# A change to a kernel

A Trainium2 kernel in raw Bass. Each change is traced through the code before it is run; then its result is given, and at the end why.

## The inputs

From the reference program:

~~~python
kernel_name = 'mk_gnn_ffn_d2_gnn_r8_45d8c4'
~~~

The reference program's inputs, by name, type and shape:

~~~text
x: float32 [6250, 256]
src: int32 [100000]
dst: int32 [100000]
edge_type_8: int32 [100000]
L0_gnn_W: float32 [8, 256, 256]
L0_gnn_attn_src: float32 [8, 32]
L0_gnn_attn_dst: float32 [8, 32]
L0_ffn_router_w: float32 [32, 256]
L0_ffn_router_b: float32 [32]
L0_ffn_W1: float32 [32, 256, 64]
L0_ffn_b1: float32 [32, 64]
L0_ffn_W2: float32 [32, 64, 256]
L0_ffn_b2: float32 [32, 256]
L1_gnn_weight: float32 [256, 256]
L1_gnn_attn_l: float32 [4, 64]
L1_gnn_attn_r: float32 [4, 64]
L1_ffn_Wr: float32 [256, 8]
L1_ffn_br: float32 [8]
L1_ffn_ln_g: float32 [8, 256]
L1_ffn_ln_b: float32 [8, 256]
L1_ffn_W1: float32 [8, 256, 1024]
L1_ffn_b1: float32 [8, 1024]
L1_ffn_W2: float32 [8, 1024, 256]
L1_ffn_b2: float32 [8, 256]
~~~

## The kernel

This version passes the check below. Parts that the changes do not touch are left out, as marked.

~~~python
import concourse.bass as bass
from concourse import mybir
from contextlib import ExitStack
F32 = mybir.dt.float32
I32 = mybir.dt.int32
F16 = mybir.dt.float16
BF16 = mybir.dt.bfloat16
ALU = mybir.AluOpType
ACT = mybir.ActivationFunctionType
AX = mybir.AxisListType
P = 128
N = 6250
D = 256
DC = D // P
# ... lines 15 to 19 left out
CE = E // C
# ... lines 21 to 23 left out
E1, F1 = 8, 1024
# ... lines 25 to 29 left out
BM = 5
# ... lines 31 to 34 left out
        self.eng, self.sem, self.n = eng, sem, 0
# ... lines 36 to 39 left out
class Count:
    def __init__(self, stage, name, ahead):
        self.sem, self.ahead = stage.sem(name), ahead
    def start(self, eng):
        eng.sem_inc(self.sem, self.ahead)
    def done(self, eng, t):
        eng.wait_ge(self.sem, t + 1 + self.ahead)
    def slot(self, eng, t):
        eng.wait_ge(self.sem, t + 1)
class Landed:
    def __init__(self, stage, name, slots, dmas=1):
        self.sems, self.step = [stage.sem(f"{name}{u}") for u in range(slots)], 16 * dmas
    def start(self, eng):
        for sem in self.sems:
            eng.sem_inc(sem, self.step)
    def slot(self, eng, i, u):
        eng.wait_ge(self.sems[u], (i + 1) * self.step)
    def all(self, eng, n):
        for u, sem in enumerate(self.sems):
# ... lines 59 to 73 left out
    def sem(self, name):
        self.sems.append(self.nc.alloc_semaphore(f"{self.name}_{name}"))
        return self.sems[-1]
    def block(self):
        return self.ctx.enter_context(self.nc.Block())
def col(ap, start, size=1):
    out = ap[:, start:start + size] if isinstance(start, int) else ap[:, bass.ds(start, size)]
    if size == 1 and len(ap.shape) > 2:
        names = " ".join("abcd"[: len(ap.shape) - 2])
        out = out.rearrange(f"p o {names} -> p (o {names})")
    return out
# ... lines 85 to 87 left out
def rows(ap, start, size):
    return ap[start:start + size, :] if isinstance(start, int) else ap[bass.ds(start, size), :]
# ... lines 90 to 95 left out
def turns(eng, n, unroll, body):
    with eng.Fori(0, n // unroll) as i:
        for u in range(unroll):
            body(i, u)
    for u in range(n % unroll):
        body(n // unroll, u)
# ... lines 102 to 109 left out
class Norm:
# ... lines 111 to 129 left out
    def statistics(self, v, ch):
# ... lines 131 to 134 left out
        v.sem_inc(self.var_ok, 1)
# ... lines 136 to 142 left out
    def normalise(self, v, t, u):
        self.t_ps.slot(v, t)
        self.nc.vector.tensor_scalar(self.xn[:, u, :], col(self.k.x, t), col(self.mean, t), col(self.rstd, t),
                                     ALU.subtract, ALU.mult).then_inc(self.xn_ok.sem, 1)
    def transpose(self, pe, t, u):
        self.xn_ok.done(pe, t)
        self.t_ok.slot(pe, t)
# ... lines 150 to 170 left out
    def keep(self, act, t, u, used):
        self.t_ps.done(act, t)
        used.slot(act, t)
        self.nc.scalar.activation(self.xT[:, u, :], self.banks[u][:, 0:D], ACT.Copy).then_inc(self.t_ok.sem, 1)
def moments(nc, ch, me, ve, mo, vo, mean, var, tmp):
    ch.link(nc.vector.tensor_tensor(tmp, me, mo, ALU.add))
    ch.link(nc.vector.tensor_scalar(mean, tmp, 0.5, None, ALU.mult))
    ch.link(nc.vector.tensor_tensor(tmp, me, mo, ALU.subtract))
# ... lines 179 to 188 left out
def prepare(nc, a, k):
    with Stage(nc, "prep") as s:
# ... lines 191 to 204 left out
        cleared, edges, weights = (s.sem(n) for n in ("cleared", "edges_loaded", "weights_loaded"))
# ... lines 206 to 222 left out
        def _(sp):
# ... lines 224 to 228 left out
            sp.dma_start(wn[:, :, :, :], a["L0_gnn_W"].rearrange("r (c p) f -> p r c f", p=P)).then_inc(weights, 16)
            with nc.allow_non_contiguous_dma(reason="short vectors onto partitions"):
                for j, name in enumerate(("L0_gnn_attn_src", "L0_gnn_attn_dst")):
                    for h in range(H0):
                        p0 = h * HD0 % P
                        sp.dma_start(ablk[p0:p0 + HD0, h * HD0 // P, j * H0 + h:j * H0 + h + 1],
                                     a[name][h:h + 1, :].rearrange("a b -> b a")).then_inc(weights, 16)
# ... lines 236 to 239 left out
            def store(t, u):
                sc_ok.done(sp, t)
                sp.dma_start(rows(k.src_tab.rearrange("(n r) h -> n (r h)", r=R), t * P, P), scores[:, u, :]).then_inc(stored.sems[u], 16)
# ... lines 243 to 256 left out
        def _(v):
# ... lines 258 to 265 left out
            v.sem_inc(consts, 1)
# ... lines 267 to 272 left out
            v.sem_inc(edges_f, 1)
# ... lines 274 to 302 left out
            def evacuate(i, u):
                sc_ps.done(v, i * 2 + u)
                stored.slot(v, i, u)
# ... lines 306 to 309 left out
        def _(pe):
# ... lines 311 to 319 left out
            pe.wait_ge(weights, 16 * 17)
# ... lines 321 to 340 left out
            def product(t, u):
                norm.t_ok.done(pe, t)
                sc_ok.slot(pe, t)
# ... lines 344 to 349 left out
def list_items(nc, a, k):
    with Stage(nc, "items") as s:
# ... lines 352 to 354 left out
        n_of, before, junk = s.sb("blocks_of_tile", [P, Q]), s.sb("items_before", [P, Q]), s.sb("junk", [P, Q])
# ... lines 356 to 360 left out
        loaded, iotas, dve, done, st = (s.sem(n) for n in ("span_loaded", "iotas", "dve", "result_ready", "tables_moved"))
# ... lines 362 to 379 left out
        def _(v):
# ... lines 381 to 385 left out
            ch.link(nc.vector.tensor_tensor(n_of[:, :], span[:, 1, :], span[:, 0, :], ALU.subtract))
            ch.link(nc.vector.tensor_scalar(n_of[:, :], n_of[:, :], 1.0, None, ALU.add))
            ch.link(nc.vector.tensor_tensor_scan(before[:, :], n_of[:, :], n_of[:, :], 0.0, ALU.add, ALU.bypass))
            ch.link(nc.vector.tensor_tensor(before[:, :], before[:, :], n_of[:, :], ALU.subtract))
# ... lines 390 to 394 left out
            ch.link(nc.vector.tensor_tensor(got[:, 0, :], item[:, :], got[:, 1, :], ALU.subtract))
# ... lines 396 to 399 left out
            v.sem_inc(done, 1)
            v.wait_ge(st, 48)
            ch.link(nc.vector.tensor_copy(k.item_i[:, :, :], item_f[:, :, :]))
def edge_scores(nc, a, k):
    with Stage(nc, "score") as s:
# ... lines 405 to 408 left out
        ids = s.sb("rows", [P, 2, C], I32)
# ... lines 410 to 412 left out
        kept_r, part = s.sb("kept_relation", [P, BM, R * H0]), s.sb("dst_part", [P, BM, H0])
# ... lines 414 to 427 left out
        def _(pool):
            nc.gpsimd.memset(zero[:, :], 0.0).then_inc(zero_ok, 1)
            def body(t, u):
                pool.wait_ge(ids_ok, t + 1)
                pool.sem_inc(begun, 1)
# ... lines 433 to 437 left out
        def _(v):
# ... lines 439 to 443 left out
            v.sem_inc(ident_ok, 1)
# ... lines 445 to 452 left out
            def items(t):
                for j in range(4):
# ... lines 455 to 464 left out
                    turned.slot(v, tn * 4 + jn)
                    hots = [one_hot(tn, jn, 0, z[len(z) - mn])]
                    selected.done(v, t * 4 + j)
                    added.slot(v, t * STEPS + BATCH[j] + 2 * STEPS - 1)
                    nc.vector.reduce_sum(part[:, 0:m, :], kept_r[:, 0:m, :].rearrange("p u (r h) -> p u h r", h=H0), AX.X).then_inc(part_ok, 1)
                    for w in range(max(m, mn)):
# ... lines 471 to 476 left out
                        if w < m:
                            added.slot(v, t * STEPS + BATCH[j] + w + 2 * STEPS - 1)
                            to = k.w[:, bass.ds(z[w] * H0, H0)]
                            nc.vector.tensor_tensor(to, to, part[:, w, :], ALU.add).then_inc(added.sem, 1)
            def source(i, u):
                t = i * 2 + u
                v.wait_ge(gathered[u], (i + 1) * C * 16)
                added.slot(v, t * STEPS + UG + 2 * STEPS - 1)
# ... lines 485 to 511 left out
            added.slot(v, NT * STEPS + 2 * STEPS - 1)
# ... lines 513 to 516 left out
        def _(pe):
            for n in (norm.t_ps, products, turned, picked):
                n.start(pe)
            pe.sem_inc(h_ps, 2)
            pe.wait_ge(ident_ok, 1)
            def body(t, u):
# ... lines 523 to 526 left out
                for j in range(4):
                    n = t * 4 + j
                    hot_ok.done(pe, n)
                    hotT_ok.slot(pe, n)
# ... lines 531 to 539 left out
                    selected.slot(pe, n)
# ... lines 541 to 544 left out
                pe.sem_inc(products.sem, 1)
# ... lines 546 to 555 left out
        def _(act):
            norm.t_ok.start(act)
            act.sem_inc(h_ok, 2)
            hotT_ok.start(act)
            def body(i, u):
                t = i * 2 + u
                norm.keep(act, t, u, products)
                stored.slot(act, i, u)
                for j in range(4):
                    n, m = t * 4 + j, BATCH[j + 1] - BATCH[j]
                    turned.done(act, n)
                    picked.slot(act, n)
# ... lines 568 to 570 left out
            turns(act, NT, 2, body)
# ... lines 572 to 576 left out
        def _(sp):
# ... lines 578 to 581 left out
            def body(t, u):
                for tab, m in k.sorted:
                    sp.dma_start(rows(tab, t * m * P, m * P).rearrange("(m p) f -> p m f", p=P),
                                 zero[:, :].rearrange("p (o f) -> p o f", o=1).broadcast_to([P, m, D])).then_inc(zeroed, 16)
                sp.wait_ge(h_ok, 2 + 4 * t + 4)
                sp.dma_start(rows(k.h_tab.rearrange("(n r) o -> n (r o)", r=R), t * P, P), hb[:, u, :]).then_inc(stored.sems[u], 16)
# ... lines 588 to 591 left out
def edge_weights(nc, a, k):
    with Stage(nc, "weight") as s:
# ... lines 594 to 598 left out
        PIECES = [(n * 12 * P, min((n + 1) * 12 * P if n < 3 else CE, CE)) for n in range(4)]
        ends = s.sb("ends", [P, 4])
        row = s.sb("rows", [1, 4, H0 * C])
# ... lines 602 to 609 left out
        def _(pool):
# ... lines 611 to 615 left out
            for c0, c1 in PIECES:
                nc.gpsimd.tensor_scalar(last_seg[:, c0:c1], d[:, c0:c1], ends[:, 3:4], carry_c[:, 1:2], ALU.is_equal, ALU.mult).then_inc(last_ok, 1)
        @block.vector
        def _(v):
# ... lines 620 to 628 left out
            v.sem_inc(ends_ok, 1)
# ... lines 630 to 642 left out
            v.sem_inc(carry_ok, 1)
            v.wait_ge(carry_ps, 1)
            ch.link(nc.vector.tensor_copy(carry_c[:, :], bank[1][:, 0:2]))
            v.sem_inc(carry_in, 1)
            for n, (c0, c1) in enumerate(PIECES):
# ... lines 648 to 654 left out
                nc.vector.tensor_tensor(seg[:, c0:c1], k.score[:, c0:c1], seg[:, c0:c1], ALU.subtract).then_inc(diff_ok, 1)
            v.wait_ge(diff_ok, len(PIECES))
# ... lines 657 to 664 left out
        def _(act):
            for n, (c0, c1) in enumerate(PIECES):
# ... lines 667 to 669 left out
        def _(pe):
# ... lines 671 to 678 left out
            for n in range(-(-NT // 4)):
                pe.wait_ge(exp_ok, min(n // 3, len(PIECES) - 1) + 1)
# ... lines 681 to 686 left out
def registers(nc, eng, ap, top):
    return nc.values_load_multi_w_load_instructions(ap, engines=(eng,), min_val=0, max_val=top,
                                                    skip_runtime_bounds_check_because="the tables are built on the chip, within the bound")[1]
def aggregate(nc, a, k):
    with Stage(nc, "sum") as s:
# ... lines 692 to 694 left out
        ids = s.sb("rows", [P, U], I32)
# ... lines 696 to 705 left out
        def _(pool):
            nc.gpsimd.memset(acc[:, :, :], 0.0).then_inc(cleared, 1)
            with pool.Fori(0, ITEMS // U) as i:
                for u in range(U):
                    if u % 4 == 0:
                        pool.wait_ge(ids_ok, i * U + u + 4)
                        pool.sem_inc(begun, 1)
                    nc.gpsimd.indirect_dma_start(got[:, u, :], None, k.h_tab, bass.IndirectOffsetOnAxis(ids[:, u:u + 1], 0)).then_inc(arrived[u], 16)
            def onto_nodes(t, u):
                pool.wait_ge(mean_ok, t + 1)
                pool.sem_inc(begun, 1)
# ... lines 717 to 719 left out
        def _(act):
            with act.Fori(0, ITEMS // U) as i:
                z = registers(nc, mybir.EngineType.Activation, k.item_i[0:1, 0, bass.ds(i * U, U)], NT * C - 1)
                for q in range(0, U, 4):
                    n = i * U + q
                    used.slot(act, n + 3)
# ... lines 726 to 736 left out
                    summed.slot(act, n + 3)
                    nc.scalar.activation(hot[:, q:q + 4, :], far[:, q:q + 4, :], ACT.Relu, scale=-1.0, bias=k.ones[:, 0:1]).then_inc(hot_ok, 4)
        @block.vector
        def _(v):
# ... lines 741 to 744 left out
            def add(n, u, b):
                summed.done(v, n)
                added.slot(v, n)
# ... lines 748 to 751 left out
            def round_(i, peeled):
                z = registers(nc, mybir.EngineType.DVE, k.item_i[0:1, 0, bass.ds(i * U, U)] if not peeled else k.item_i[0:1, 0, 0:U], NT * C - 1)
                b = blocks(0, U - LAG) if peeled else blocks(i * U - LAG, U)
                for u in range(U):
                    w = k.w[:, bass.ds(z[u] * H0, H0)]
                    v.wait_ge(arrived[u], (i + 1) * 16)
                    summed.slot(v, i * U + u)
# ... lines 759 to 763 left out
                    elif u >= LAG:
# ... lines 765 to 800 left out
class Route:
    def __init__(self, nc, s, k, experts, top, spare=0, step=P):
# ... lines 803 to 806 left out
        self.expert = s.sb("expert", [1, self.tiles], I32)
# ... lines 808 to 843 left out
    def vector(self, v, ch):
# ... lines 845 to 852 left out
        v.sem_inc(self.picked, 1)
# ... lines 854 to 867 left out
        ch.link(nc.vector.tensor_tensor(self.start_row[:, :], self.start_row[:, :], self.count[:, :], ALU.subtract))
        ch.link(nc.vector.tensor_tensor(self.running[:, :, :], self.running[:, :, :], self.total[:, :, :], ALU.subtract))
# ... lines 870 to 883 left out
        ch.link(nc.vector.tensor_copy(self.expert[:, :], self.expert_f[:, :]))
# ... lines 885 to 893 left out
def moe0(nc, a, k):
    with Stage(nc, "moe0") as s:
        bank = s.banks()
        norm = Norm(nc, s, k, bank[0:2])
        route = Route(nc, s, k, E0, 1)
        route.work_in(s, bank)
        T = route.tiles
# ... lines 901 to 904 left out
        ids = s.sb("rows", [P, 4], I32)
        xi, xT = s.sb("tile", [P, 4, D]), s.sb("tile_T", [P, 4, D])
# ... lines 907 to 913 left out
        tile_in = [s.sem(f"tile_loaded{u}") for u in range(4)]
        out_ok = Landed(s, "y_written", 4)
        x_ps, x_ok, h_ps, h_ok, ht_ps, ht_ok, y_ps, y_add, y_ok = (Count(s, n, 4) for n in (
# ... lines 917 to 919 left out
        def _(pool):
            route.pool()
            def scatter(i, u):
# ... lines 923 to 925 left out
                pool.sem_inc(begun, 1)
                nc.gpsimd.indirect_dma_start(k.xs0, bass.IndirectOffsetOnAxis(ids[0:m, u:u + 1], 0), xi[0:m, u, :], None).then_inc(scattered[u], 16)
# ... lines 928 to 930 left out
            def load(i, u):
                x_ps.slot(pool, i * 4 + u)
                pool.dma_start(xi[:, u, :], rows(k.xs0, (i * 4 + u) * P, P)).then_inc(tile_in[u], 16)
            turns(pool, T + 4, 4, load)
            pool.wait_ge(all_out, 1)
            def gather(i, u):
# ... lines 937 to 939 left out
                pool.sem_inc(begun, 1)
# ... lines 941 to 943 left out
        def _(sp):
# ... lines 945 to 953 left out
            def save(i, u):
                y_ok.done(sp, i * 4 + u)
                sp.dma_start(rows(k.ys0, (i * 4 + u) * P, P), y[:, u, :]).then_inc(out_ok.sems[u], 16)
            turns(sp, T, 4, save)
            out_ok.all(sp, T)
            sp.sem_inc(all_out, 1)
        @block.scalar
        def _(act):
# ... lines 962 to 966 left out
            def columns(t, u):
                x_ps.done(act, t)
# ... lines 969 to 981 left out
        def _(v):
# ... lines 983 to 989 left out
            def logits(i, u):
                lg_ps.done(v, i * 2 + u)
                nc.vector.tensor_tensor(col(route.logits, i * 2 + u), bank[2 + u][:, 0:E0], rb[:, :], ALU.add).then_inc(lg_ok.sem, 1)
            norm.lead(v, lambda t, u: norm.normalise(v, t, u), logits)
            lg_ok.done(v, NT - 1)
            route.vector(v, ch)
            v.sem_inc(route_ok, 1)
            def send(i, u):
# ... lines 998 to 1000 left out
                nc.vector.tensor_scalar(xi[:, u, :], col(k.x, t), col(norm.mean, t), col(norm.rstd, t), ALU.subtract, ALU.mult)
                nc.vector.tensor_copy(ids[:, u:u + 1], col(route.place[0], t)).then_inc(row_ok, 1)
# ... lines 1003 to 1006 left out
            with v.Fori(0, T // 4) as i:
                e = registers(nc, mybir.EngineType.DVE, route.expert[0:1, bass.ds(i * 4, 4)], E0 - 1)
# ... lines 1009 to 1011 left out
                for u in range(4):
                    y_ps.done(v, i * 4 + u)
                    out_ok.slot(v, i, u)
# ... lines 1015 to 1017 left out
            def address(i, u):
                nc.vector.tensor_copy(ids[:, u:u + 1], col(route.place[0], i * 4 + u)).then_inc(row_ok, 1)
# ... lines 1020 to 1043 left out
        def _(pe):
# ... lines 1045 to 1051 left out
            def product(t, u):
                norm.t_ok.done(pe, t)
                lg_ok.slot(pe, t)
# ... lines 1055 to 1058 left out
            route.tensor(pe)
            pe.wait_ge(route_ok, 1)
            pe.wait_ge(loaded, 5 * 16)
            for n in (x_ps, h_ps, ht_ps, y_ps):
                n.start(pe)
            def turn(i, u):
                pe.wait_ge(tile_in[u], (i + 1) * 16)
                for c in range(DC):
                    last = nc.tensor.transpose(bank[2 * u + 1][:, D + c * P:D + (c + 1) * P], xi[:, u, c * P:(c + 1) * P], k.ident[:, :])
                last.then_inc(x_ps.sem, 1)
            for u in range(4):
                turn(0, u)
            with pe.Fori(0, T // 4) as i:
                e = registers(nc, mybir.EngineType.PE, route.expert[0:1, bass.ds(i * 4, 4)], E0 - 1)
# ... lines 1073 to 1078 left out
                for u in range(4):
                    y_add.slot(pe, i * 4 + u)
# ... lines 1081 to 1088 left out
def attend1(nc, a, k):
    with Stage(nc, "gnn1") as s:
# ... lines 1091 to 1096 left out
        ids = s.sb("rows", [P, 2, 2, 4], I32)
# ... lines 1098 to 1109 left out
        def _(pool):
            nc.gpsimd.memset(ablk[:, :, :], 0.0).then_inc(cleared, 1)
            pool.wait_ge(tables, 1)
            def gather(n, p, m):
                pool.wait_ge(ids_ok, n + 1)
                pool.sem_inc(begun, 1)
# ... lines 1116 to 1121 left out
        def _(sp):
# ... lines 1123 to 1131 left out
            def save(t, u):
                g_ok.done(sp, t)
                sp.dma_start(rows(k.g_tab, t * P, P), g[:, u, :]).then_inc(stored.sems[u], 16)
                sp.dma_start(rows(k.l_tab, t * P, P), g[:, u, D + H1:W]).then_inc(stored.sems[u], 16)
            tiles(sp, NT, 2, save)
            stored.all(sp, NT)
            sp.sem_inc(tables, 1)
        @block.scalar
        def _(act):
            norm.root(act)
            g_ok.start(act)
            def emit(i, u):
                xt_ps.done(act, i * 2 + u)
                stored.slot(act, i, u)
# ... lines 1146 to 1158 left out
        def _(v):
# ... lines 1160 to 1170 left out
            def attend(i, p, m):
# ... lines 1172 to 1178 left out
                nc.vector.tensor_tensor(a4, a4, b(mx[:, 0:m], H1), ALU.subtract).then_inc(al_ok, 1)
# ... lines 1180 to 1211 left out
        def _(pe):
# ... lines 1213 to 1226 left out
            def product(t, u):
                norm.t_ok.done(pe, t)
                g_ok.slot(pe, t)
# ... lines 1230 to 1233 left out
B1 = 2 * P
SPARE = 2 + route_tiles(E1, 2, B1) % 2
T1 = route_tiles(E1, 2, B1) + route_tiles(E1, 2, B1) % 2
MC = F1 // P
XS, WS, HS = 64.0, 256.0, 64.0
def route1(nc, a, k):
    with Stage(nc, "route1") as s:
        bank = s.banks()
        norm = Norm(nc, s, k, bank[0:2])
        route = k.route1
        route.work_in(s, bank)
        wr, br = s.sb("router", [P, DC, E1]), s.sb("router_bias", [P, E1])
        st2, mean2, rstd2, var2, sd2, tmp2 = s.sb("stats2", [P, NT, 6]), *(s.sb(n, [P, NT]) for n in ("mean2", "rstd2", "var2", "sd2", "tmp2"))
        ids, out = s.sb("rows", [P, 4, 2], I32), s.sb("out", [P, 4, D])
# ... lines 1248 to 1255 left out
        def _(pool):
            route.pool()
            def scatter(i, u):
# ... lines 1259 to 1261 left out
                pool.sem_inc(begun, 1)
                for j in range(2):
                    nc.gpsimd.indirect_dma_start(k.xs1, bass.IndirectOffsetOnAxis(ids[0:m, u, j:j + 1], 0), out[0:m, u, :], None).then_inc(scattered[u], 16)
# ... lines 1265 to 1268 left out
        def _(sp):
            sp.dma_start(wr[:, :, :], a["L1_ffn_Wr"].rearrange("(c p) e -> p c e", p=P)).then_inc(loaded, 16)
            sp.dma_start(br[:, :], a["L1_ffn_br"].rearrange("(o e) -> o e", o=1).broadcast_to([P, E1])).then_inc(loaded, 16)
# ... lines 1272 to 1275 left out
            norm.root(act)
            tiles(act, NT, 2, lambda t, u: norm.keep(act, t, u, lg_ps))
            act.wait_ge(var2_ok, 1)
            nc.scalar.activation(sd2[:, :], var2[:, :], ACT.Sqrt).then_inc(sd2_ok, 1)
            act.wait_ge(diff_ok, 1)
            nc.scalar.activation(k.share[1][:, :], k.share[1][:, :], ACT.Exp).then_inc(share_ok, 1)
        @block.vector
        def _(v):
            ch = Chain(v, norm.dve)
            norm.statistics(v, ch)
            v.wait_ge(loaded, 32)
            lg_ok.start(v)
            def logits(i, u):
                lg_ps.done(v, i * 2 + u)
                nc.vector.tensor_tensor(col(route.logits, i * 2 + u), bank[2 + u][:, 0:E1], br[:, :], ALU.add).then_inc(lg_ok.sem, 1)
            def normalise(t, u):
                norm.normalise(v, t, u)
                norm.xn_ok.done(v, t)
                nc.vector.bn_stats(col(st2, t), norm.xn[:, u, :]).then_inc(mid_ok, 1)
            norm.lead(v, normalise, logits)
            lg_ok.done(v, NT - 1)
            v.wait_ge(mid_ok, NT)
            me, ve, mo, vo = (st2[:, :, i] for i in (1, 2, 4, 5))
            tmp, var, mean = tmp2[:, :], var2[:, :], mean2[:, :]
            moments(nc, ch, me, ve, mo, vo, mean, var, tmp)
            v.sem_inc(var2_ok, 1)
            v.wait_ge(sd2_ok, 1)
            rsqrt_newton(nc, ch, rstd2[:, :], tmp, var, sd2[:, :])
            route.vector(v, ch)
            ch.link(nc.vector.tensor_tensor(k.share[1][:, :], route.best[1][:, :], route.best[0][:, :], ALU.subtract))
            v.sem_inc(diff_ok, 1)
            v.wait_ge(share_ok, 1)
            ch.link(nc.vector.tensor_scalar(k.share[0][:, :], k.share[1][:, :], 1.0, None, ALU.add))
            ch.link(nc.vector.reciprocal(k.share[0][:, :], k.share[0][:, :]))
            ch.link(nc.vector.tensor_tensor(k.share[1][:, :], k.share[1][:, :], k.share[0][:, :], ALU.mult))
            c0 = NT
            def send(i, u):
                t = i * 4 + u
                if not isinstance(i, int) or i:
                    v.wait_ge(scattered[u], i * 32)
                nc.vector.tensor_scalar(mid[:, u, :], col(k.x, t), col(norm.mean, t), col(norm.rstd, t), ALU.subtract, ALU.mult).then_inc(mid_ok, 1)
                for j in range(2):
                    nc.vector.tensor_copy(ids[:, u, j:j + 1], col(route.place[j], t))
                v.wait_ge(mid_ok, NT + 1 + t)
                nc.vector.tensor_scalar(out[:, u, :], mid[:, u, :], col(mean2, t), col(rstd2, t), ALU.subtract, ALU.mult).then_inc(row_ok, 1)
            rounds(v, NT, 4, send)
        @block.tensor
        def _(pe):
            pe.wait_ge(loaded, 32)
            norm.t_ps.start(pe)
            lg_ps.start(pe)
            def product(t, u):
                norm.t_ok.done(pe, t)
                lg_ok.slot(pe, t)
                for c in range(DC):
                    last = nc.tensor.matmul(bank[2 + u][:, 0:E1], norm.xT[:, u, c * P:(c + 1) * P], wr[:, c, :], start=(c == 0), stop=(c == DC - 1))
                last.then_inc(lg_ps.sem, 1)
            norm.feed(pe, product)
            route.tensor(pe)
def experts1(nc, a, k):
    with Stage(nc, "moe1") as s:
        bank = s.banks()
        Q = MC // 2
        route, DVE, PE, SC = k.route1, mybir.EngineType.DVE, mybir.EngineType.PE, mybir.EngineType.Activation
        w1 = [s.sb(f"w1_{n}", [P, DC, E1 * F1], F16) for n in ("high", "low")]
        w2 = [s.sb(f"w2_{n}", [P, MC, E1 * D], F16) for n in ("high", "low")]
        stage = s.sb("stage", [P, 3, 2048])
        lg, lb, b1 = s.sb("gain_T", [P, DC, E1]), s.sb("shift_T", [P, DC, E1]), s.sb("b1_T", [P, E1, MC])
        rows8, rowsb = s.sb("gain_rows", [E1, 2, D]), s.sb("b1_rows", [E1 * MC, P])
        b2 = s.sb("b2", [P, E1, D])
        xi, xe = s.sb("tile", [P, 2, 2, D]), s.sb("tile_T", [P, 2, DC, B1])
        xh = [s.sb(f"x_{n}", [P, 2, DC, B1], F16) for n in ("high", "low")]
        hg = s.sb("hidden", [P, Q, 2 * B1])
        hh = [s.sb(f"hidden_{n}", [P, 2, MC, B1], F16) for n in ("high", "low")]
        y = s.sb("y", [P, 2, 2, D])
        small, small_ps, small_ok = s.sem("small_loaded"), s.sem("small_in_psum"), s.sem("small_ready")
        staged = [s.sem(f"staged{u}") for u in range(3)]
        high_ok, low_ok = Count(s, "high_ready", 3), Count(s, "low_ready", 3)
        tile_in, out_ok = [s.sem(f"tile_loaded{u}") for u in range(2)], Landed(s, "y_written", 2)
        x_ps, xe_ok, xs_ok, y_ps, y_ok = (Count(s, n, 2) for n in (
# ... lines 1356 to 1366 stand in the diff
        def _(sp):
            sp.dma_start(rows8[:, 0, :], a["L1_ffn_ln_g"]).then_inc(small, 16)
            sp.dma_start(rows8[:, 1, :], a["L1_ffn_ln_b"]).then_inc(small, 16)
            sp.dma_start(rowsb[:, :], a["L1_ffn_b1"].rearrange("e (m p) -> (e m) p", p=P)).then_inc(small, 16)
# ... lines 1371 to 1377 stand in the diff
            with sp.Fori(0, T1 // 2) as i:
                for u in range(2):
                    y_ok.done(sp, i * 2 + u)
                    sp.dma_start(rows(k.ys1, (i * 2 + u) * B1, B1).rearrange("(h p) f -> p h f", p=P), y[:, u]).then_inc(out_ok.sems[u], 16)
# ... lines 1382 to 1395 stand in the diff
            act.wait_ge(small_ok, 1)
            xe_ok.start(act)
# ... lines 1398 to 1403 stand in the diff
                                                scale=col(lg[:, c, :], e), bias=col(lb[:, c, :], e))
                last.then_inc(xe_ok.sem, 1)
            def gelu(t, u, e):
                for q in range(Q):
                    h_ps.done(act, Q * t + q)
                    hs_ok.slot(act, Q * t + q)
                    for m in range(2):
                        last = nc.scalar.activation(hg[:, q, m * B1:(m + 1) * B1], bank[q][:, m * B1:(m + 1) * B1], ACT.Gelu,
                                                    scale=1.0 / (XS * WS), bias=col(b1[:, :, 2 * q + m], e))
                    last.then_inc(hg_ok.sem, 1)
            e = registers(nc, SC, route.expert[0:1, 0:2], E1 - 1)
            turn(0, 0, e[0])
            turn(1, 1, e[1])
            gelu(0, 0, e[0])
            with act.Fori(0, T1 // 2) as i:
                e = registers(nc, SC, route.expert[0:1, bass.ds(i * 2, 4)], E1 - 1)
                for u in range(2):
                    turn(i * 2 + 2 + u, u, e[2 + u])
                    gelu(i * 2 + 1 + u, 1 - u, e[1 + u])
        @block.vector
        def _(v):
            low_ok.start(v)
            v.wait_ge(small, 64)
            v.wait_ge(small_ps, 1)
# ... lines 1428 to 1434 stand in the diff
            for n in (xs_ok, xhi_ok, hs_ok, hhi_ok, y_ok):
                n.start(v)
            def split_x(t, u):
                xe_ok.done(v, t)
                if not isinstance(t, int) or t > 0:
                    v.wait_ge(h_ps.sem, Q * t)
                nc.vector.tensor_copy(xh[0][:, u], xe[:, u]).then_inc(xhi_ok.sem, 1)
                xhi_ok.done(v, t)
                nc.vector.tensor_tensor(xh[1][:, u], xe[:, u], xh[0][:, u], ALU.subtract).then_inc(xs_ok.sem, 1)
            def split_h(t, u):
                for q in range(Q):
                    hg_ok.done(v, Q * t + q)
                    if q == 0:
                        y_ps.slot(v, t)
                    f, high, low = hg[:, q, :], *(flat(part[:, u, 2 * q:2 * q + 2, :]) for part in hh)
                    nc.vector.tensor_scalar(high, f, HS, None, ALU.mult).then_inc(hhi_ok.sem, 1)
                    hhi_ok.done(v, Q * t + q)
                    nc.vector.scalar_tensor_tensor(low, f, HS, high, ALU.mult, ALU.subtract).then_inc(hs_ok.sem, 1)
            def result(i, u, e):
                y_ps.done(v, i * 2 + u)
                out_ok.slot(v, i, u)
                nc.vector.scalar_tensor_tensor(y[:, u], bank[6 + u][:, :].rearrange("p (h f) -> p h f", h=2), 1.0 / (HS * WS),
                                               col(b2, e).rearrange("p (o f) -> p o f", o=1).broadcast_to([P, 2, D]), ALU.mult, ALU.add).then_inc(y_ok.sem, 1)
            split_x(0, 0)
            split_x(1, 1)
            split_h(0, 0)
            with v.Fori(0, T1 // 2) as i:
                e = registers(nc, DVE, route.expert[0:1, bass.ds(i * 2, 2)], E1 - 1)
                for u in range(2):
                    split_x(i * 2 + 2 + u, u)
                    split_h(i * 2 + 1 + u, 1 - u)
                    result(i, u, e[u])
        @block.tensor
        def _(pe):
            pe.wait_ge(small, 64)
            for j in range(2):
                for c in range(DC):
                    o = (j * DC + c) * E1
                    nc.tensor.transpose(bank[7][:, o:o + E1], rows8[:, j, c * P:(c + 1) * P], k.ident[0:E1, 0:E1])
            nc.tensor.transpose(bank[7][:, 4 * E1:4 * E1 + E1 * MC], rowsb[:, :], k.ident[0:E1 * MC, 0:E1 * MC]).then_inc(small_ps, 1)
            pe.wait_ge(small_ok, 1)
            for n in (x_ps, h_ps, y_ps):
                n.start(pe)
            passes = ((0, 0), (0, 1), (1, 0))
            def turn(i, u):
                pe.wait_ge(tile_in[u], (i + 1) * 16)
                xe_ok.slot(pe, i * 2 + u)
                for c in range(DC):
                    for h in range(2):
# ... lines 1484 to 1489 stand in the diff
                    hg_ok.slot(pe, Q * t + q)
                    for m in range(2):
                        for n, (pw, px) in enumerate(passes):
                            for c in range(DC):
                                last = nc.tensor.matmul(bank[q][:, m * B1:(m + 1) * B1], w1[pw][:, c, bass.ds(e * F1 + (2 * q + m) * P, P)], xh[px][:, u, c, :],
                                                        start=(n == 0 and c == 0), stop=(n == 2 and c == DC - 1))
                    last.then_inc(h_ps.sem, 1)
            def down(t, u, e):
                y_ok.slot(pe, t)
                hs_ok.done(pe, Q * t + Q - 1)
                for h in range(2):
                    for m in range(MC):
                        for n, (pw, ph) in enumerate(passes):
# ... lines 1503 to 1517 stand in the diff
    with Stage(nc, "last") as s:
        ids = s.sb("rows", [P, 4, 2], I32)
        x, y = s.sb("x", [P, 4, D]), s.sb("y", [P, 4, 2, D])
        sent = [s.sem(f"x_loaded{u}") for u in range(4)]
        arrived = [s.sem(f"arrived{u}") for u in range(4)]
        ids_ok, begun, half, out_ok, free = s.sem("ids_ready"), s.sem("gathers_begun"), s.sem("half"), Count(s, "out_ready", 4), Landed(s, "out_stored", 4)
        block = s.block()
        def size(t):
            return P if not isinstance(t, int) or t < NT - 1 else TAIL
        @block.gpsimd
        def _(pool):
            def gather(t, u):
                pool.wait_ge(ids_ok, t + 1)
                pool.sem_inc(begun, 1)
                m = size(t)
                for j in range(2):
                    nc.gpsimd.indirect_dma_start(y[0:m, u, j, :], None, k.ys1, bass.IndirectOffsetOnAxis(ids[0:m, u, j:j + 1], 0)).then_inc(arrived[u], 16)
            tiles(pool, NT, 4, gather)
        @block.scalar
        def _(act):
            def load(i, u):
                free.slot(act, i, u)
                act.dma_start(x[:, u, :], rows(k.x3, (i * 4 + u) * P, P)).then_inc(sent[u], 16)
            turns(act, NT, 4, load)
        @block.sync
        def _(sp):
            free.start(sp)
            def save(t, u):
                out_ok.done(sp, t)
                m = size(t)
                sp.dma_start(rows(a["out"], t * P, m), x[0:m, u, :]).then_inc(free.sems[u], 16)
            tiles(sp, NT, 4, save)
            free.all(sp, NT)
        @block.vector
        def _(v):
            out_ok.start(v)
            def address(t, u):
                for j in range(2):
                    last = nc.vector.tensor_copy(ids[:, u, j:j + 1], col(k.route1.place[j], t))
                last.then_inc(ids_ok, 1)
            def add(i, u):
                t = i * 4 + u
                m = size(t)
                v.wait_ge(arrived[u], (i + 1) * 32)
                v.wait_ge(sent[u], (i + 1) * 16)
                nc.vector.scalar_tensor_tensor(x[0:m, u, :], y[0:m, u, 0, :], col(k.share[0], t)[0:m], x[0:m, u, :], ALU.mult, ALU.add).then_inc(half, 1)
                v.wait_ge(half, t + 1)
                nc.vector.scalar_tensor_tensor(x[0:m, u, :], y[0:m, u, 1, :], col(k.share[1], t)[0:m], x[0:m, u, :], ALU.mult, ALU.add).then_inc(out_ok.sem, 1)
            for u in range(4):
                address(u, u)
            with v.Fori(0, NT // 4 - 1) as i:
                for u in range(4):
                    add(i, u)
                    address(i * 4 + 4 + u, u)
            for u in range(4):
                add(NT // 4 - 1, u)
            address(NT - 1, 0)
            add(NT // 4, 0)
def store(nc, a, k):
    with Stage(nc, "store") as s:
        st = s.sem("stored")
        block = s.block()
        @block.sync
        def _(sp):
            sp.dma_start(a["out"][0:(NT - 1) * P, :].rearrange("(t p) f -> p t f", p=P), k.x[:, 0:NT - 1, :]).then_inc(st, 16)
            sp.dma_start(a["out"][(NT - 1) * P:N, :], k.x[0:TAIL, NT - 1, :]).then_inc(st, 16)
            sp.wait_ge(st, 32)
class Kept:
    pass
def build(nc, a, stop=99):
    k = Kept()
    k.span_tab = nc.dram_tensor("span_tab", [2, C * NT], F32).ap()
    k.src_tab = nc.dram_tensor("src_tab", [NPAD * R, H0], F32).ap()
    k.item_tab = nc.dram_tensor("item_tab", [3, -(-ITEMS_MAX // P) * P], F32).ap()
    k.h_tab = nc.dram_tensor("h_tab", [NPAD * R, D], F32).ap()
    per0, per1 = -(-(route_tiles(E0, 1) + 4) // NT), -(-(T1 + 2) * B1 // (NT * P))
    k.xs0 = nc.dram_tensor("sorted0", [per0 * NT * P, D], F32).ap()
    k.ys0 = nc.dram_tensor("results0", [route_tiles(E0, 1) * P, D], F32).ap()
    k.xs1 = nc.dram_tensor("sorted1", [per1 * NT * P, D], F32).ap()
    k.ys1 = nc.dram_tensor("results1", [T1 * B1, D], F32).ap()
# ... lines 1598 to 1600 left out
    k.sorted = [(k.xs0, per0), (k.xs1, per1)]
    with Stage(nc, "all") as s:
        k.iota, k.ident, k.before, k.ones = (s.sb(n, [P, P]) for n in ("iota", "ident", "before", "ones"))
        k.col = s.sb("col", [P, 1])
        k.share = [s.sb(f"share{j}", [P, NT]) for j in range(2)]
        k.route1 = Route(nc, s, k, E1, 2, SPARE, B1)
# ... lines 1607 to 1658 left out
~~~

## The check

Each version is built for the chip and then run in the instruction-level simulator with its race detector on. The run must end, and the outputs must be finite and agree with the reference within bounds. A version can fail by a data race, a semaphore race, a deadlock, NaN or inf, wrong values, a read of memory that it has not written, or a refusal by the build. The simulator fills memory that was never written with NaN and refuses most reads of bytes that still belong to an earlier tile.

## Change 1, to the kernel above

~~~diff
--- before.py
+++ after.py
@@ -1356,11 +1356,12 @@
             "x_in_psum", "xe_ready", "x_split", "y_in_psum", "y_ready"))
         h_ps, hg_ok, hs_ok = Count(s, "hidden_in_psum", Q), Count(s, "hidden_ready", Q), Count(s, "hidden_split", Q)
         xhi_ok, hhi_ok = Count(s, "x_high", 2), Count(s, "hidden_high", Q)
-        PIECES = 2 * E1
+        PIECES, FIRST = 2 * E1, 4
+        pool_free, pieces_ok, scaled = s.sem("stage_emptied_by_pool"), s.sem("pieces_ready"), s.sem("piece_scaled")
         block = s.block()
         def part(n):
-            e = n % E1
-            if n < E1:
+            e = n // 2
+            if n % 2 == 0:
                 return [t[:, :, e * F1:(e + 1) * F1] for t in w1], DC, a["L1_ffn_W1"][e].rearrange("(c p) h -> p c h", p=P)
             return [t[:, :, e * D:(e + 1) * D] for t in w2], MC, a["L1_ffn_W2"][e].rearrange("(c p) h -> p c h", p=P)
         @block.sync
@@ -1371,7 +1372,10 @@
             v = a["L1_ffn_b2"].rearrange("e h -> (e h)").rearrange("(o n) -> o n", o=1)
             sp.dma_start(flat(b2[:, :, :]), v.broadcast_to([P, v.shape[1]])).then_inc(small, 16)
             for n in range(PIECES):
-                low_ok.slot(sp, n)
+                if 3 <= n < FIRST + 3:
+                    low_ok.done(sp, n - 3)
+                elif n >= FIRST + 3:
+                    sp.wait_ge(pool_free, n - 3 - FIRST + 1)
                 _, m, src = part(n)
                 sp.dma_start(stage[:, n % 3, :].rearrange("p (c h) -> p c h", c=m), src).then_inc(staged[n % 3], 16)
             out_ok.start(sp)
@@ -1382,14 +1386,23 @@
             out_ok.all(sp, T1)
         @block.gpsimd
         def _(pool):
-            def load(i, u):
-                x_ps.slot(pool, i * 2 + u)
-                pool.dma_start(xi[:, u], rows(k.xs1, (i * 2 + u) * B1, B1).rearrange("(h p) f -> p h f", p=P)).then_inc(tile_in[u], 16)
-            turns(pool, T1 + 2, 2, load)
+            pool.sem_inc(pieces_ok, FIRST)
+            for n in range(FIRST, PIECES):
+                to, m, _ = part(n)
+                pool.wait_ge(staged[n % 3], 16 * (n // 3 + 1))
+                raw = stage[:, n % 3, :].rearrange("p (c h) -> p c h", c=m)
+                nc.gpsimd.tensor_scalar(raw, raw, WS, None, ALU.mult).then_inc(scaled, 1)
+                pool.wait_ge(scaled, (n - FIRST) * 2 + 1)
+                nc.gpsimd.tensor_copy(to[0], raw).then_inc(scaled, 1)
+                pool.wait_ge(scaled, (n - FIRST) * 2 + 2)
+                nc.gpsimd.tensor_tensor(to[1], raw, to[0], ALU.subtract).then_inc(pieces_ok, 1)
+                pool.sem_inc(pool_free, 1)
         @block.scalar
         def _(act):
             high_ok.start(act)
-            for n in range(PIECES):
+            for n in range(2):
+                act.dma_start(xi[:, n], rows(k.xs1, n * B1, B1).rearrange("(h p) f -> p h f", p=P)).then_inc(tile_in[n], 16)
+            for n in range(FIRST):
                 to, m, _ = part(n)
                 act.wait_ge(staged[n % 3], 16 * (n // 3 + 1))
                 nc.scalar.activation(to[0], stage[:, n % 3, :].rearrange("p (c h) -> p c h", c=m), ACT.Copy, scale=WS).then_inc(high_ok.sem, 1)
@@ -1398,6 +1411,7 @@
             hg_ok.start(act)
             def turn(t, u, e):
                 x_ps.done(act, t)
+                act.dma_start(xi[:, u], rows(k.xs1, (t + 2) * B1, B1).rearrange("(h p) f -> p h f", p=P)).then_inc(tile_in[u], 16)
                 xs_ok.slot(act, t)
                 for c in range(DC):
                     last = nc.scalar.activation(xe[:, u, c, :], bank[4 + u][:, c * B1:(c + 1) * B1], ACT.Identity,
@@ -1428,7 +1442,7 @@
             for j, t in ((0, lg), (1, lb)):
                 nc.vector.tensor_scalar(t[:, :, :], bank[7][:, j * DC * E1:(j + 1) * DC * E1].rearrange("p (c e) -> p c e", c=DC), XS, None, ALU.mult)
             nc.vector.tensor_copy(b1[:, :, :], bank[7][:, 4 * E1:4 * E1 + E1 * MC].rearrange("p (e m) -> p e m", e=E1)).then_inc(small_ok, 1)
-            for n in range(PIECES):
+            for n in range(FIRST):
                 to, m, _ = part(n)
                 high_ok.done(v, n)
                 nc.vector.scalar_tensor_tensor(to[1], stage[:, n % 3, :].rearrange("p (c h) -> p c h", c=m), WS, to[0], ALU.mult, ALU.subtract).then_inc(low_ok.sem, 1)
@@ -1484,6 +1498,9 @@
                         o = c * B1 + h * P
                         last = nc.tensor.transpose(bank[4 + u][:, o:o + P], xi[:, u, h, c * P:(c + 1) * P], k.ident[:, :])
                 last.then_inc(x_ps.sem, 1)
+            def weights(t):
+                e = nc.tensor.value_load(col(route.expert, t), min_val=0, max_val=E1 - 1)
+                pe.wait_ge(pieces_ok, e * 2 + 2)
             def up(t, u, e):
                 xs_ok.done(pe, t)
                 for q in range(Q):
@@ -1503,15 +1520,17 @@
                             last = nc.tensor.matmul(bank[6 + u][:, h * D:(h + 1) * D], hh[ph][:, u, m, h * P:(h + 1) * P], w2[pw][:, m, bass.ds(e * D, D)],
                                                     start=(m == 0 and n == 0), stop=(m == MC - 1 and n == 2))
                 last.then_inc(y_ps.sem, 1)
-            low_ok.done(pe, PIECES - 1)
+            low_ok.done(pe, FIRST - 1)
             e = registers(nc, PE, route.expert[0:1, 0:2], E1 - 1)
             turn(0, 0)
             turn(0, 1)
+            weights(0)
             up(0, 0, e[0])
             with pe.Fori(0, T1 // 2) as i:
                 e = registers(nc, PE, route.expert[0:1, bass.ds(i * 2, 3)], E1 - 1)
                 for u in range(2):
                     turn(i + 1, u)
+                    weights(i * 2 + 1 + u)
                     up(i * 2 + 1 + u, 1 - u, e[1 + u])
                     down(i * 2 + u, u, e[u])
 def combine1(nc, a, k):
~~~

### Trace

1. The hunks, in order.
- Hunk 1: adds `FIRST = 4` and the semaphores `pool_free`, `pieces_ok`, `scaled`. `part(n)` now gives expert `n // 2`, `w1` for even n and `w2` for odd n.
- Hunk 2: the SP wait before loading `stage[:, n % 3]` becomes `low_ok.done(sp, n - 3)` for n = 3..6 and `pool_free >= n - 6` for n = 7..15.
- Hunk 3: Pool loses the `xi` loads. It scales `stage` in place, writes `w1`/`w2` high and low for n = 4..15, and increments `scaled`, `pieces_ok`, `pool_free`. ACT loads `xi[:, 0]`, `xi[:, 1]` and splits only n = 0..3.
- Hunk 4: ACT `turn` loads `xi[:, u]` for tile t + 2 after `x_ps.done(act, t)`.
- Hunk 5: DVE makes the low parts for n = 0..3 only.
- Hunk 6: `weights(t)` makes PE wait for `pieces_ok >= e * 2 + 2`.
- Hunk 7: PE waits on `low_ok.done(pe, 3)` and calls `weights` before each `up`.

2. `part(n)` shapes. Even n: `stage` slot of 2048 as c = 2, h = 1024, target `[P, 2, 1024]`. Odd n: c = 8, h = 256, target `[P, 8, 256]`. Both match. Over n = 0..15 each expert's `w1` and `w2` columns are written once, high and low.

3. SP loads for n = 0..6. `low_ok` has ahead 3, so `done(sp, t)` waits for t + 4. n = 0, 1, 2 load fresh slots with no wait. n = 3 waits for 4, the DVE low of piece 0, which itself followed `high_ok.done(v, 0)`. n = 4 waits for 5 (piece 1), n = 5 for 6 (piece 2), n = 6 for 7 (piece 3, slot 0). DVE reaches 3 + 4 = 7. Each increment is attached to the last reader of the slot, and ACT's read precedes it through `high_ok`. These four reloads are ordered.

4. `staged` counts. Pool n = 4 waits `staged[1] >= 32` (loads 1 and 4), n = 5 `staged[2] >= 32`, n = 6 `staged[0] >= 48`, n = 15 `staged[0] >= 96` (loads 0, 3, 6, 9, 12, 15). The counts agree, and each later load on a slot is issued behind a wait.

5. Pool's own chain for one piece. For n = 4: `tensor_scalar(raw, raw, WS)` raises `scaled` to 1, wait 1, `tensor_copy(to[0], raw)` raises it to 2, wait 2, then `tensor_tensor(to[1], raw, to[0])`. For n = 15: waits 23 and 24, with 24 increments made. The read-after-write edges are closed by attached increments. All operands are SBUF, which Pool may touch. The F16 outputs and the mixed F32/F16 inputs use the ordinary fp32 elementwise path; whether the builder restricts such a mix on Pool, the Trainium skill does not say.

6. Does `pool_free` mean that the slot has been read? The lines are `nc.gpsimd.tensor_tensor(to[1], raw, to[0], ALU.subtract).then_inc(pieces_ok, 1)` followed at once by `pool.sem_inc(pool_free, 1)`. No wait on `pieces_ok` and no drain stands between them. The Trainium skill, "VectorE: DVE Perf Modes", lists a semaphore op among the instructions that the sequencer handles alone. The Trainium skill, "PSUM — Partial Sum Buffer", states that the sequencer only waits for earlier instructions to be dispatched, so a trailing increment is not a completion signal. The wait on `scaled` before the subtract covers the copy, not the subtract.

7. Following it with numbers. n = 4 uses slot 1. Pool dispatches the subtract that reads `stage[:, 1, :]` and raises `pool_free` to 1. SP at n = 7 passes `sp.wait_ge(pool_free, 1)` and starts the DMA that writes `stage[:, 7 % 3 = 1, :]`. The earlier SP waits in its stream are on `low_ok` only, a DVE count that carries nothing about Pool. The subtract's completion goes to `pieces_ok`, on which SP never waits. So the DMA write of piece 7 and Pool's read of piece 4 touch the same 8 KiB per partition with nothing ordering them. The pattern repeats at every later load, for example n = 11 (waits 5, piece 8, slot 2) and n = 15 (waits 9, piece 12, slot 0). This is a write-after-read race that exists on every schedule.

8. `pieces_ok`. Pool's sequencer adds 4 at the start, then each subtract adds 1, reaching 16. Expert e needs 2e + 2. For e = 0 and 1 that is 2 and 4, met by the initial 4; their data is covered by `low_ok.done(pe, 3)`, a wait for 7. For e = 2 it is 6, pieces 4 and 5. For e = 7 it is 16, piece 15. The first subtract follows the initial increment in Pool's stream, and each subtract follows a wait on its own `scaled` steps. A wait for 2 against a jump from 0 to 4 is met by that one increment alone. `down(t)` uses the expert whose `weights(t)` preceded `up(t)`, and 2e + 2 includes the `w2` piece 2e + 1. The counts hold.

9. `weights` index. The last trip i = T1/2 − 1, u = 1 reads `route.expert` column T1. The existing load `bass.ds(i * 2, 3)` already spans T1 − 2..T1, so the column is inside the table and written. A wait with a register value on PE occurs elsewhere with loop indices; the handling of `value_load` itself is not in the printed lines.

10. The moved `xi` loads. `x_ps.done(act, t)` waits t + 3, the last transpose of tile t out of `xi[:, u]`, then the DMA refills it for tile t + 2. PE `turn(i, u)` waits `tile_in[u] >= (i + 1) * 16`: tile 0 needs 16 (initial load), tile 2 needs 32 (from ACT `turn(0)`). ACT `turn(0)` needs PE `turn(0, 0)`, which needs `xe_ok.slot`, met by `xe_ok.start(act)`. No cycle arises.

11. The tail of those loads. ACT runs `turn` for t up to T1 + 1, so tiles T1 + 2 and T1 + 3 are loaded, where the removed Pool loop stopped at T1 + 1. Rows reach (T1 + 4) · 256, while `k.xs1` holds `per1 * NT * P` rows, rounded up from (T1 + 2) · 256. NT is 49, so the granule is 6272 rows. `route_tiles` is left out, so T1 and the slack cannot be formed; a slack under 512 rows would be an overrun. These two DMAs are also never waited on, so they may be in flight at the end of the stage. Both matters come at the end of the tile loop.

12. Removed waits. Pool's `x_ps.slot` is replaced by step 10's wait. SP's `low_ok.slot` is replaced by hunk 2. `low_ok` and `high_ok` end at 7, and no remaining wait asks for more.

13. Weighing. The race of step 7 is certain on every schedule and is met at the load of piece 7, early in `experts1`. The unwaited tail DMAs and the possible overrun of step 11 come later, the overrun possibly at build time if bounds are checked statically, but it rests on unseen values. The forecast is a data race on `stage[:, 1, :]` between the SP DMA and Pool's subtract.

Verdict before the run: it fails with a data race (chance of passing: 7 in 100).

### Result

The version failed with a data race.

~~~text
RaceCondition: Single-core race (core 0)
WRITE(moe1_stage) without proper synchronization with prior op READ(moe1_stage) which is Pool instruction #2078, but this WRITE is only synchronized with Pool instructions through #2077. The current op is SDMA packets on HWDGE queue of SP (qSPDynamicHW) engines 0,1,2,3,4,5,6,7,8,9,10,11,12,13,14,15 (#448 on engine 0).
Prior Instruction I-8793 :  PL TensorTensor wait:S[moe1_piece_scaled]>=2 out=[dt.float16@moe1_w1_low_set+2048:[[16384, 128], [8192, 2], [1, 1024]]] in=[dt.float32@moe1_stage_set+2048:[[6144, 128], [1, 2048]], dt.float16@moe1_w1_high_set+2048:[[16384, 128], [8192, 2], [1, 1024]]] op=AluOpType.subtract  update:S[moe1_pieces_ready]++1
Current Instruction I-8733 :  SP DMACopy wait:S[moe1_stage_emptied_by_pool]>=1 out=[dt.float32@moe1_stage_set+2048:[[6144, 128], [256, 8], [1, 256]]] in=[dt.float32@in_L1_ffn_W2_dram_set+786432:[[256, 128], [32768, 8], [1, 256]]] queue=qSPDynamicHW mode=Copy oob_is_err=True cce_op=AluOpType.bypass single_packet=False ant_dge_precooked=True  update:S[moe1_staged1]+=16
~~~

## Trying a fix

Step 7 found it: Pool #2078 is piece 4's subtract reading slot 1, I-8733 is piece 7's load admitted by `pool_free >= 1`, and #2077 is the copy. `pool_free` must follow the subtract's completion. Step 11's unawaited tail loads of `xi` also need a completion wait.

~~~diff
--- before.py
+++ after.py
@@ -1397,4 +1397,5 @@
                 pool.wait_ge(scaled, (n - FIRST) * 2 + 2)
                 nc.gpsimd.tensor_tensor(to[1], raw, to[0], ALU.subtract).then_inc(pieces_ok, 1)
+                pool.wait_ge(pieces_ok, n + 1)
                 pool.sem_inc(pool_free, 1)
         @block.scalar
@@ -1435,4 +1436,6 @@
                     turn(i * 2 + 2 + u, u, e[2 + u])
                     gelu(i * 2 + 1 + u, 1 - u, e[1 + u])
+            for u in range(2):
+                act.wait_ge(tile_in[u], (T1 // 2 + 2) * 16)
         @block.vector
         def _(v):
~~~

After piece n the count `pieces_ok` is 4 + (n - 3) = n + 1, so `pool_free` rises only after the subtract. Each `tile_in` receives one initial load and T1 // 2 + 1 from `turn`, so the final wait is reachable. Pool's new wait asks only for its own subtract, issued just before it, so it adds no cycle. The remaining risks are the register-valued wait in `weights` and the unseen size of `k.xs1`; both look likely to hold. Chance of passing: 80 in 100.

The patched version passed the check.

The run confirms the patch as a whole, though the patched version was not run on a chip. It cures the fault: Pool now raises `pool_free` only after the subtract has completed. What it gives up is Pool's freedom to issue the next piece meanwhile; an SP wait on `pieces_ok >= n - 2` would also order the load. The final `tile_in` waits were not tested alone. The forecast's view of `k.xs1` guessed at left-out lines.

## Why change 1 failed

The rule comes from the Trainium skill, "PSUM — Partial Sum Buffer": a sequencer instruction waits only for dispatch of earlier work, so its increment, with no wait or drain between, does not signal the completion of that work. Before the change, `low_ok.slot(sp, n)` protected this load, since `low_ok` was attached to the slot's last reader. By that rule a chip is exposed too: the DMA can overwrite `raw` during the subtract and corrupt the low weights (not run).

The trace in hindsight. Steps 6 and 7 decided it, naming the slot and pieces 4 and 7, and they hold.

The risk of step 11, the unwaited tail loads into `xi`, is closed in the patched version by the final waits on `tile_in`. Whether those loads alone fail the check is not run. The patched version keeps the reads up to tile T1 + 3 and drew no bounds error. The builder also accepted Pool's mixed F32/F16 operands (step 5) and `value_load` (step 9). The slack that step 11 leaves open depends on left-out lines.

To carry over. When work on a staging slot moves to another engine in raw Bass, check that the semaphore which lets the DMA refill the slot covers the completion of the slot's last reader, for example by `.then_inc` on that reader or on a drain after it, or by a wait on that reader's completion before it is raised. A standalone `sem_inc` placed after that reader, with no wait or drain between, does not signal its completion.
